# A change to a kernel

A Trainium2 kernel in raw Bass. Each change is traced through the code before it is run; then its result is given, and at the end why.

## The inputs

From the reference program:

~~~python
kernel_name = 'mk_gnn_preln_d2_gnn_r8_50a306'
~~~

The reference program's inputs, by name, type and shape:

~~~text
x: float32 [6250, 128]
src: int32 [106250]
dst: int32 [106250]
edge_attr_128: float32 [106250, 128]
L0_gnn_lin_w: float32 [3, 128, 128]
L0_gnn_lin_b: float32 [3, 128]
L0_gnn_linl_w: float32 [3, 128, 128]
L0_gnn_linl_b: float32 [3, 128]
L0_gnn_linr_w: float32 [3, 128, 128]
L0_gnn_ln_g: float32 [2, 128]
L0_gnn_ln_b: float32 [2, 128]
L1_gnn_msg_w1: float32 [384, 128]
L1_gnn_msg_b1: float32 [128]
L1_gnn_msg_w2: float32 [128, 128]
L1_gnn_msg_b2: float32 [128]
L1_gnn_upd_w1: float32 [256, 128]
L1_gnn_upd_b1: float32 [128]
L1_gnn_upd_w2: float32 [128, 128]
L1_gnn_upd_b2: float32 [128]
~~~

## The kernel

This version passes the check below. Parts that the changes do not touch are left out, as marked.

~~~python
from contextlib import ExitStack
import numpy as np
import concourse.bass as bass
from concourse import mybir
N, D, E = 6250, 128, 106250
P = 128
NT = -(-N // P)
NPAD = NT * P
K = 8
GE = P * K
RING = 4
NG = RING * (-(-E // (GE * RING)))
# ... lines 13 to 16 left out
BW = TB * P
assert NB * TB == NT
EPS = 1e-5
TW = 8
BN = 256
NC = EPAD // P
NCOL = NC + 8
PAIRS = NPAD // (2 * TW)
# ... lines 25 to 30 stand in the diff
F32, BF16, I32, F16 = mybir.dt.float32, mybir.dt.bfloat16, mybir.dt.int32, mybir.dt.float16
ALU, ACT, AX = mybir.AluOpType, mybir.ActivationFunctionType, mybir.AxisListType
C_IOTA, C_BASE, C_NODE, C_ID, C_END = 0, P, P + NT, P + 2 * NT, 2 * P + 2 * NT
MATS = ["lin0", "lin1", "lin2", "wl0", "wl1", "wl2", "wr0", "wr1", "wr2",
        "m_src", "m_dst", "m_edge", "m_w2", "u_x", "u_agg", "u_w2"]
ROWS = ["lin_b0", "lin_b1", "lin_b2", "wl_b0", "wl_b1", "wl_b2", "m_b1", "m_b2", "u_b2"]
# ... lines 37 to 39 left out
def gnn_kernel(nc, x, src, dst, src_c, dst_c, dst_t, dst_g, dst_r, edge_attr, consts, codes, bases,
               mats, rows, cols, out):
    ctx = ExitStack()
    with ctx:
        def sb(name, shape, dt=F32):
            return ctx.enter_context(nc.sbuf_tensor(name, shape, dt))
        def sem(name):
            return ctx.enter_context(nc.semaphore(name))
# ... lines 48 to 54 stand in the diff
        con = sb("con", [P, C_END])
        iota = sb("iota", [P, CODES], F16)
        mat = sb("mat", [P, len(MATS), D])
        col = sb("col", [P, len(COLS)])
        row_parts = sb("row_parts", [P, len(ROWS), D], BF16)
        row_sum = sb("row_sum", [P, P], BF16)
        ub2 = sb("ub2", [P, D])
        ones = sb("ones", [P, P], BF16)
# ... lines 63 to 66 left out
        ends_i = sb("ends_i", [NG, 3, K], I32)
        ends_f = sb("ends_f", [NG, 3, K])
        win_m = sb("win_m", [NG, 2], I32)
        win_s = sb("win_s", [NG, 2], I32)
        win = sb("win", [1, NG, 4], I32)
# ... lines 72 to 85 stand in the diff
        ea = [buf[:, i * GE:(i + 1) * GE] for i in range(2)]
        eat = buf[:, 2 * GE:3 * GE]
# ... lines 88 to 90 left out
        urelu_b = small[:, 0:4, :].rearrange("p t f -> p (t f)")[:, 0:BW]
        flat = rows_g[:, :, :, :].rearrange("p r k f -> p (r k f)")
# ... lines 93 to 108 stand in the diff
        rstd = sb("rstd", [P, 2])
        tmp = tab[1][:, :, :].rearrange("p a n -> p (a n)").bitcast(F32)
# ... lines 111 to 127 left out
        odd = slot[0][0:1, 5 * TCOL:6 * TCOL]
        first_f = slot[0][0:1, 0:PAIRS]
        end_f = [slot[0][0:1, i * PAIRS:(i + 1) * PAIRS] for i in (1, 2)]
        steps = own_h[:, 0:14 * 2 * PAIRS].rearrange("p (j t) -> p j t", j=14)
        def pb(name):
# ... lines 133 to 144 stand in the diff
        in_con, in_row, in_mat = sem("in_con"), sem("in_row"), sem("in_mat")
        in_ends, in_edges = sem("in_ends"), sem("in_edges")
        in_x = [sem(f"in_x{b}") for b in range(NB)]
        row_split, rows_split = sem("row_split"), sem("rows_split")
        ready, chain = sem("ready"), sem("chain")
        ends_made, ends_out, ends_in = sem("ends_made"), sem("ends_out"), sem("ends_in")
        scanned, turned_ends, ends_kept = sem("scanned"), sem("turned_ends"), sem("ends_kept")
        stepped, counted, spans = sem("stepped"), sem("counted"), sem("spans")
        b_stats, b_std, b_rstd, b_norm = sem("b_stats"), sem("b_std"), sem("b_rstd"), sem("b_norm")
# ... lines 154 to 162 stand in the diff
        averaged, projected, measured, rooted = (sem(n) for n in ("averaged", "projected", "measured", "rooted"))
        normed, flipped, feat_made, lin_made = (sem(n) for n in ("normed", "flipped", "feat_made", "lin_made"))
# ... lines 165 to 171 stand in the diff
        in_dst, cnt_in, cleared = sem("in_dst"), sem("cnt_in"), sem("cleared")
        x1_in, final_out = sem("x1_in"), sem("final_out")
        idx_in = [sem(f"idx_in{s}") for s in range(RING)]
        gathered = [sem(f"gathered{s}") for s in range(RING)]
        passed = sem("passed")
        e_hot, e_summed, e_added = sem("e_hot"), sem("e_summed"), sem("e_added")
        ea_in = [sem("ea_in0"), sem("ea_in1")]
        dt_in = [sem("dt_in0"), sem("dt_in1")]
        turned, eat_made, hot_t, q_added = sem("turned"), sem("eat_made"), sem("hot_t"), sem("q_added")
        m_done, m_sum, m_relu, msg_used = sem("m_done"), sem("m_sum"), sem("m_relu"), sem("msg_used")
        u_mean, u_proj, u_bias, u_agg, u_prod, u_sum, u_relu, u_out, u_sb = (
            sem("u_" + n) for n in ("mean", "proj", "bias", "agg", "prod", "sum", "relu", "out", "sb"))
        M = {k: mat[:, i, :] for i, k in enumerate(MATS)}
        R = {k: row_parts[:, i, :] for i, k in enumerate(ROWS)}
        C = {k: col[:, i:i + 1] for i, k in enumerate(COLS)}
        ident = con[:, C_ID:C_ID + P]
        def tile(t, i):
            return t[:, bass.ds(i * P, P)]
# ... lines 190 to 197 left out
        def dsts(t, u, w):
            return t[:, bass.ds(u * BN, w)]
        class Step:
# ... lines 201 to 208 left out
            def then(self):
                return Step(self.g + 1, self.like + 1, False)
            def ended(self, lead):
                return self.g + (lead + 1)
            def turn(self):
                return (self.g - (self.par - 2)) * 8
        LEAD = 2
        LAST = Step(3 * NBK - 1, 3 * NBK - 1)
        def run_steps(eng, do):
# ... lines 218 to 224 stand in the diff
                    do(Step(g, g))
        class Windows:
# ... lines 227 to 234 left out
            def load(self, j):
                for i, r in enumerate(self.old):
                    self.eng.reg_mov(r, self.now[4 * (RING - 3 + i // 3) + i % 3])
                self.eng.load(self.now, win[0:1, bass.ds(j * RING, RING), :].rearrange("o g c -> o (g c)"))
            def regs(self, s):
                return self.now[4 * s:4 * s + 3] if s >= 0 else self.old[3 * (s + 3):3 * (s + 3) + 3]
            def of(self, s):
# ... lines 242 to 250 left out
        class Pairs:
            def __init__(self, eng, name):
                self.eng = eng
                self.r = [eng.alloc_register(f"{name}_span{i}") for i in range(8)]
                self.ext = eng.alloc_register(f"{name}_ext")
                self.over = eng.alloc_register(f"{name}_over")
                eng.reg_mov(self.ext, 0)
            def load(self, pair):
                self.eng.load(self.r, span[0:1, bass.ds(pair, 4), :].rearrange("o t c -> o (t c)"))
            def load_one(self, pair):
                self.eng.load(self.r[0:2], span[0:1, bass.ds(pair, 1), :].rearrange("o t c -> o (t c)"))
            def first(self, i):
                return self.eng.snap(self.r[2 * i], min_val=0, max_val=NC)
            def end(self, i):
                return self.eng.snap(self.r[2 * i + 1], min_val=2, max_val=NC + 2)
            def count(self):
                return self.eng.snap(self.ext, min_val=0, max_val=1 << 20)
            def used(self):
                self.eng.reg_add(self.ext, self.ext, 1)
            def load_over(self):
                self.eng.load([self.over], over[0:1, 0:1])
            def is_over(self):
                return self.eng.snap(self.over, min_val=0, max_val=1)
# ... lines 274 to 291 left out
        def _(sp):
# ... lines 293 to 297 left out
            sp.dma_start(con[:, :], consts).then_inc(in_con, 16)
            sp.dma_start(iota[:, :], codes).then_inc(in_con, 16)
            sp.dma_start(base, bases).then_inc(in_con, 16)
            sp.dma_start(row[:, :, :], rows.partition_broadcast(P)).then_inc(in_row, 16)
# ... lines 302 to 312 left out
            def load_adj(s):
                n = s.then()
                sp.wait_ge(summed_up, s.g)
                if s.like == NBK - 1:
# ... lines 317 to 343 stand in the diff
                if NBK - 1 <= s.like < 3 * NBK - 1:
                    load_adj(s)
# ... lines 346 to 354 stand in the diff
                else:
                    sp.wait_ge(kept, s.u + 1)
                    sp.dma_start(node_rows(x1_dram, s.u, s.w), tiles(keep[:, 0:s.w])).then_inc(x1_out, 16)
                    sp.wait_ge(staged, s.u + 1)
                    sp.dma_start(node_rows(table, s.u, s.w), tiles(stage[:, 0:s.w])).then_inc(tab_out, 16)
            run_steps(sp, steps_of)
            store(LAST)
            sp.wait_ge(summed_up, 3 * NBK)
            sp.wait_ge(averaged, LAST.ended(LEAD))
            def group_loads(j, s, again):
                g = j * RING + s
                if again:
                    sp.wait_ge(gathered[s], j * 16 * K)
                    sp.sem_inc(passed, 1)
                sp.dma_start(idx[:, s, :], src[:, bass.ds(g * K, K)]).then_inc(idx_in[s], 16)
                sp.wait_ge(turned, g + 1)
                sp.sem_inc(passed, 1)
# ... lines 372 to 375 left out
                sp.sem_inc(passed, 1)
                sp.dma_start(dtb[s % 2], dst_t[bass.ds(g, 1), :].partition_broadcast(P)).then_inc(dt_in[s % 2], 16)
# ... lines 378 to 384 left out
        def _(pool):
            pool.sem_inc(m_relu, RING)
            pool.wait_ge(ends_made, 1)
            pool.dma_start(ends_dram.rearrange("r (g k) -> g r k", k=K), ends_f[:, :, :]).then_inc(ends_out, 16)
            pool.wait_ge(ends_out, 16)
            pool.dma_start(ends[:, :, 0:NC], ends_dram.rearrange("(o r) c -> o r c", o=1)).then_inc(ends_in, 16)
# ... lines 391 to 404 stand in the diff
            pool.wait_ge(tab_out, 16 * (NBK + 1))
            with pool.Fori(0, SUPER) as j:
                for s in range(RING):
                    pool.wait_ge(m_relu, j * RING + s + 1)
                    pool.wait_ge(idx_in[s], (j + 1) * 16)
                    pool.sem_inc(passed, 1)
# ... lines 411 to 416 left out
        def _(pe):
            w = Windows(pe, "pe")
            pairs = Pairs(pe, "pe")
# ... lines 420 to 430 left out
            def mm(at, lhs, rhs, start, stop):
                return nc.tensor.matmul(at, lhs, rhs, start=start, stop=stop, skip_group_check=True)
# ... lines 433 to 439 left out
            def lin_block(b):
# ... lines 441 to 445 left out
                acc = (ps_h, ps_x)[b % 2]
# ... lines 447 to 482 left out
            pe.wait_ge(spans, 2)
            pairs.load_over()
            def make_pair(pair, i):
# ... lines 486 to 492 stand in the diff
                    if pair == 0:
                        pe.wait_ge(b_split, NB)
                    if pair >= 2:
                        pe.wait_ge(evac, pair - 1)
                else:
                    pe.wait_ge(evac, pair - 1)
# ... lines 499 to 501 left out
                with pe.If(pairs.first(r) + 2 < pairs.end(r)):
                    with pe.Fori(pairs.first(r) + 2, pairs.end(r)):
                        pe.wait_ge(ext_hot, pairs.count() + 1)
                        mm(at[0], ext_lo[:, 0, :], ext_mov[:, 0, :], False, True)
                        mm(at[1], ext_lo[:, 1, :], ext_mov[:, 1, :], False, True).then_inc(ext_used, 1)
                        pairs.used()
                mm(at[1], lo[:, r, 3 * P:4 * P], mov[:, r, 2, :], False, True).then_inc(built, 1)
            def sum_tile(s, t):
# ... lines 510 to 519 stand in the diff
                        pe.wait_ge(up_kept, s.prev.u + 2)
# ... lines 521 to 564 stand in the diff
            def feed(s):
                l = s.layer
# ... lines 567 to 579 left out
            def steps_of(s):
                if s.layer == 0:
                    pe.wait_ge(evac, (s.g + 1) * PB if s.w == BN else PAIRS)
                else:
                    pe.wait_ge(adj_in[s.par], (s.g - (NBK - 1 - s.par)) * 8)
                pe.wait_ge(averaged, s.g + LEAD - 1)
                if s.like == 0:
                    pe.wait_ge(b_split, NB)
                after = {3: project, 7: flip, 10: feed} if s.pairs == PB else {1: project, 3: flip, 5: feed}
                if s.makes:
                    per = -(-(NT - 1) // s.pairs)
                    for i in range(s.pairs):
                        make_pair((s.g + 1) * PB + i, i)
                        for t in range(i * per, min((i + 1) * per, NT - 1)):
                            sum_tile(s, t)
                        if s.prev and i in after:
# ... lines 596 to 606 stand in the diff
                sum_tile(s, NT - 1).then_inc(summed_up, 1)
            for i in range(PB):
                make_pair(i, i)
            run_steps(pe, steps_of)
            project(LAST)
            flip(LAST)
            feed(LAST)
# ... lines 614 to 622 left out
            def sum_visits(window, rows_of, rows_sem, rows_value):
                pe.wait_ge(rows_sem, rows_value)
                pe.sem_inc(passed, 1)
# ... lines 626 to 646 left out
            def edge_products(m, s):
                acc = ps_m[s % 2]
# ... lines 649 to 653 left out
            def node_products(s):
                acc = ps_m[s % 2]
# ... lines 656 to 716 left out
        def _(act):
# ... lines 718 to 726 left out
            def feat_block(b):
                act.wait_ge(b_turn, b + 1)
                nc.scalar.activation(blk(x_all, b), ps_t[:, 0:BW], ACT.Relu).then_inc(b_feat, 1)
# ... lines 730 to 734 left out
            for b in range(NB):
# ... lines 736 to 738 left out
                if b == 1:
                    act.wait_ge(turned_ends, 1)
                    nc.scalar.activation(edge_cols, ps_b[:, 0:14], ACT.Copy).then_inc(ends_kept, 1)
# ... lines 742 to 745 left out
            act.wait_ge(xt_out, 16 * NB)
            def keep_pair(pair, i, par, again):
# ... lines 748 to 757 stand in the diff
                    .then_inc(rooted, 1)
            def features(s):
                act.wait_ge(flipped, s.g + 1)
                if s.layer < 2:
                    act.wait_ge(feat_out, (s.g + 1) * 16)
                    nc.scalar.activation(feat[:, 0:s.w], ps_turn[:, 0:s.w], ACT.Identity,
                                         bias=C[f"b{s.layer}"], scale=C[f"g{s.layer}"]).then_inc(feat_made, 1)
                else:
                    nc.scalar.activation(feat[:, 0:s.w], ps_turn[:, 0:s.w], ACT.Relu).then_inc(feat_made, 1)
            def first_part(s):
                act.wait_ge(lin_made, s.g + 1)
                part = dsts(tab[(s.layer + 1) % 2][:, 0, :], s.u, s.w)
                if s.layer < 2:
                    nc.scalar.activation(part, ps_lin[:, 0:s.w], ACT.Relu).then_inc(part_made, 1)
                else:
                    act.wait_ge(tab_out, (s.u + 1) * 16)
                    nc.scalar.activation(stage[:, 0:s.w], ps_lin[:, 0:s.w], ACT.Copy).then_inc(staged, 1)
# ... lines 775 to 782 stand in the diff
                        keep_pair((s.g + 1) * PB + i, i, 1 - s.par, again)
# ... lines 784 to 797 stand in the diff
            def eat_group(m):
                act.wait_ge(turned, m + 3)
                act.wait_ge(m_done, m + 2)
                nc.scalar.activation(eat, ps_t[:, :], ACT.Copy).then_inc(eat_made, 1)
# ... lines 802 to 806 left out
            def update_load(b):
                act.wait_ge(u_agg, b + 1)
                act.sem_inc(passed, 1)
                act.dma_start(tiles(blk(cnt, b)), dram_blk(x1_dram, b)).then_inc(x1_in, 16)
# ... lines 811 to 813 left out
            def update_store(b):
                act.wait_ge(u_sb, b + 1)
                act.sem_inc(passed, 1)
# ... lines 817 to 852 left out
        def _(dve):
            w = Windows(dve, "dve")
            pairs = Pairs(dve, "dve")
# ... lines 856 to 862 left out
            prev = dve.alloc_register("dve_prev")
            leftover = dve.alloc_register("dve_left")
            for r in (visit, qvisit, prev, leftover):
                dve.reg_mov(r, 0)
            dve.sem_inc(e_added, 2)
# ... lines 868 to 875 stand in the diff
            for i in range(3):
                dve.memset(row_sum[32 * i:32 * i + 1, :], 1.0)
            dve.memset(ends, MANY)
# ... lines 879 to 884 stand in the diff
            dve.wait_ge(in_ends, 32)
            by_chunk = [t.rearrange("g (k e) -> g k e", e=P) for t in (dst_g_sb, dst_r_sb)]
# ... lines 887 to 901 left out
            def norm_block(b):
                at = slice(b * TB, (b + 1) * TB)
                dve.wait_ge(b_std, b + 1)
                dve.reciprocal(rstd_b[:, at], std_b[:, at]).then_inc(b_rstd, 1)
# ... lines 906 to 914 left out
            def split_block(b):
                acc = (ps_h, ps_x)[b % 2][:, 0:BW]
                part = [blk(tab[0][:, i, :], b) for i in range(3)]
# ... lines 918 to 920 left out
                dve.tensor_tensor(part[2], rest_b, part[1], ALU.subtract).then_inc(b_split, 1)
            def edge_codes():
                dve.wait_ge(in_edges, 32)
                at, of = two_i, slice(1, NC + 1)
# ... lines 925 to 930 stand in the diff
                link(dve.tensor_scalar(at, src_i, P - 1, None, ALU.bitwise_and))
                link(dve.tensor_tensor(line[:, of], line[:, of], at, ALU.add))
# ... lines 933 to 945 left out
            def step_chunks(r):
                if r == 0:
                    dve.wait_ge(in_con, 48)
# ... lines 949 to 989 left out
            dve.wait_ge(spans, 2)
# ... lines 991 to 995 left out
            def make_hot(pair, i):
                if i % 4 == 0:
                    pairs.load(pair)
                r = i % 4
# ... lines 1000 to 1010 stand in the diff
                with dve.If(first + 2 < pairs.end(r)):
                    with dve.Fori(first + 2, pairs.end(r)) as c:
                        make_further(c, pair * 2, 2)
            def make_further(c, t, n):
# ... lines 1015 to 1021 stand in the diff
                dve.wait_ge(ext_rel, e + 1)
                for k in range(n):
                    last = make_lo(ext_lo[:, k, :], 0, k, 4)
                last.then_inc(ext_hot, 1)
                pairs.used()
            def make_left(s):
                with dve.If(0 < pairs.is_over()):
                    with dve.Fori(0, s.w // (2 * TW)) as p:
                        pairs.load_one(s.u * PB + p)
                        for j in range(2):
                            with dve.Fori(pairs.first(0) + j, pairs.end(0) + j) as c:
# ... lines 1033 to 1044 stand in the diff
                    at[0] += 1
# ... lines 1046 to 1072 stand in the diff
                dve.sem_inc(passed, 1)
                for h in range(n):
                    last = dve.bn_aggr(mv[:, h, :], st6[:, h, :])
                last.then_inc(measured, 1)
                if s.layer == 2:
                    dve.wait_ge(x1_out, (s.u + 1) * 16)
                    for h in range(n):
                        c = slice(h * P, (h + 1) * P)
# ... lines 1081 to 1087 stand in the diff
                then(dve.reciprocal(rstd[:, 0:n], std[:, 0:n]))
                for h in range(n):
                    c = slice(h * P, (h + 1) * P)
                    last = dve.tensor_scalar(y[:, c], z[:, c], mv[:, h, 0:1], rstd[:, h:h + 1],
# ... lines 1092 to 1098 stand in the diff
                    then(dve.scalar_tensor_tensor(rest[:, 0:s.w], ps_lin[:, 0:s.w], 0.0, part[0],
                                                  ALU.max, ALU.subtract))
                else:
                    then(dve.tensor_tensor(rest[:, 0:s.w], ps_proj[:, 0:s.w], part[0], ALU.subtract))
                then(dve.tensor_scalar(part[1], rest[:, 0:s.w], 1.0, None, ALU.mult))
                dve.tensor_tensor(part[2], rest[:, 0:s.w], part[1], ALU.subtract).then_inc(split, 1)
            def group_windows():
# ... lines 1106 to 1108 left out
                dve.tensor_scalar(win_s[:, 1:2], win_s[:, 1:2], 1.0, None, ALU.add).then_inc(win_made, 1)
                dve.wait_ge(in_dst, 16)
                link(dve.tensor_copy(dst_f[:, :], dst_f[:, :].bitcast(I32)))
            def window_ends():
# ... lines 1113 to 1115 left out
                while step < NG:
                    link(dve.tensor_tensor(least[:, 1 - at, 0:P], least[:, at, 0:P], least[:, at, step:step + P],
                                           ALU.min))
# ... lines 1119 to 1133 stand in the diff
                    split_parts(s.prev)
                if s.like == NBK:
                    group_windows()
                if s.like == 2 * NBK:
                    window_ends()
                make_left(s)
# ... lines 1140 to 1146 stand in the diff
            dve.wait_ge(cleared, 1)
            dve.wait_ge(cnt_in, 16)
            dve.wait_ge(win_done, 1)
            dve.wait_ge(split, LAST.ended(LEAD))
            def add_last(v):
# ... lines 1152 to 1155 left out
                dve.tensor_tensor(a, a, ps_a[:, bass.ds((v + 1) % 2, 1), 0:P], ALU.add).then_inc(e_added, 1)
            def hot_visits(window, g):
                with dve.Fori(*window) as n:
                    v = dve.snap(visit, min_val=1, max_val=1 << 20)
                    dve.wait_ge(e_summed, v + 1)
                    dve.scalar_tensor_tensor(
# ... lines 1162 to 1165 left out
                        ALU.add, ALU.is_equal).then_inc(e_hot, 1)
# ... lines 1167 to 1229 left out
def kernel(x, src, dst, edge_attr_128, L0_gnn_lin_w, L0_gnn_lin_b, L0_gnn_linl_w, L0_gnn_linl_b, L0_gnn_linr_w,
# ... lines 1231 to 1241 left out
    srcs, dsts = flat_src.reshape(NG, P, K), flat_dst.reshape(NG, P, K)
# ... lines 1243 to 1249 left out
    lin, wl, wr = (np.asarray(a).transpose(0, 2, 1) for a in (L0_gnn_lin_w, L0_gnn_linl_w, L0_gnn_linr_w))
# ... lines 1251 to 1280 left out
~~~

## The check

Each version is built for the chip and then run in the instruction-level simulator with its race detector on. The run must end, and the outputs must be finite and agree with the reference within bounds. A version can fail by a data race, a semaphore race, a deadlock, NaN or inf, wrong values, a read of memory that it has not written, or a refusal by the build. The simulator fills memory that was never written with NaN and refuses most reads of bytes that still belong to an earlier tile. The race detector takes semaphore waits and drains, with what follows from them, as order. Queue order serves between TensorE's matmuls and transposes, except in the row-tile case below; on another engine it does not order a compute instruction's write after an earlier compute instruction's read, whatever the distance. It also counts as data races, when nothing orders them, two engines on one PSUM bank and 32-partition quadrant, reads included; two matmuls from different row tiles of one tiling mode into one bank and quadrant; and two Pool instructions in which different Q7 cores both read or both write the same 16 partitions, the cores being counted from each operand's start partition. A wait on an engine's compute instruction covers its earlier compute instructions. Most reads of SBUF or PSUM bytes last written under another tensor's name are refused, padding included.

## Change 1, to the kernel above

~~~diff
--- before.py
+++ after.py
@@ -25,6 +25,7 @@
 PB = BN // (2 * TW)
 NBK = -(-NPAD // BN)
 CODES = NT * TW
+WIDE = CODES + TW
 TCOL = 896
 FULL = E // P
 MANY = 1e6
@@ -48,7 +49,7 @@
         table = nc.dram_tensor("table", (NPAD, D), F32).ap()
         x1_dram = nc.dram_tensor("x1_dram", (NPAD, D), F32).ap()
         xt_dram = nc.dram_tensor("xt_dram", (P, NPAD), F32).ap()
-        rc_dram = nc.dram_tensor("rc_dram", (1, NPAD), F32).ap()
+        rc_dram = nc.dram_tensor("rc_dram", (NT, P), F32).ap()
         win_dram = nc.dram_tensor("win_dram", (NG, 2), I32).ap()
         ends_dram = nc.dram_tensor("ends_dram", (3, NC), F32).ap()
         adj_dram = nc.dram_tensor("adj_dram", (NBK, P, NT, BN), BF16).ap()
@@ -72,14 +73,14 @@
         least = sb("least", [1, 2, 2 * P])
         over_f = sb("over_f", [1, 2])
         over = sb("over", [1, 1], I32)
-        ring = sb("ring", [P, 2, NT, BN], BF16)
+        ring = sb("ring", [P, 2, NT + 1, BN], BF16)
         tab = [sb("tab0", [P, 3, NPAD], BF16), sb("tab1", [P, 3, NPAD], BF16)]
         own = sb("own", [P, NPAD])
         rows_g = sb("rows_g", [P, RING, K, D])
         idx = sb("idx", [P, RING, K], I32)
         onehot = sb("onehot", [P, 2, K, P])
         small = sb("small", [P, 13, BN])
-        slot = [ring[:, i, :, :].rearrange("p s n -> p (s n)").bitcast(F32) for i in range(2)]
+        slot = [ring[:, i, 0:NT, :].rearrange("p s n -> p (s n)").bitcast(F32) for i in range(2)]
         agg, cnt = slot
         q_parts = tab[1]
         buf = tab[0][:, :, :].rearrange("p a n -> p (a n)").bitcast(F32)
@@ -93,16 +94,21 @@
         code, line = flat[:, 0:NCOL], flat[:, NCOL:2 * NCOL]
         base = flat[:, 2 * NCOL:2 * NCOL + 2 * PAIRS]
         span = flat[0:1, 2 * NCOL + 2 * PAIRS:2 * NCOL + 4 * PAIRS].bitcast(I32).rearrange("o (t c) -> o t c", c=2)
+        place = flat[:, 2 * NCOL + 4 * PAIRS:3 * NCOL + 4 * PAIRS]
         own_h = own[:, :].bitcast(BF16)
         lo = own_h[:, 0:4 * 512].rearrange("p (s c) -> p s c", s=4)
-        mov = own_h[:, 4 * 512:4 * 512 + 12 * CODES].rearrange("p (s k c) -> p s k c", s=4, k=3)
+        mov = own_h[:, 4 * 512:4 * 512 + 12 * WIDE].rearrange("p (s k c) -> p s k c", s=4, k=3)
         rel = sb("rel", [P, 5, 4])
         ext = onehot[:, :, :, :].rearrange("p s k n -> p (s k n)").bitcast(BF16)
         ext_lo = ext[:, 0:256].rearrange("p (s c) -> p s c", s=2)
-        ext_mov = ext[:, 256:256 + 2 * CODES].rearrange("p (s c) -> p s c", s=2)
-        left = ext[:, 256 + 2 * CODES:256 + 3 * CODES]
-        mean, z, y, feat, rest, keep, stage, *two = (small[:, i, :] for i in range(13))
-        res, xin, rc = two[0:2], two[2:4], two[4:6]
+        ext_mov = ext[:, 256:256 + 2 * WIDE].rearrange("p (s c) -> p s c", s=2)
+        left = ext[:, 256 + 2 * WIDE:256 + 3 * WIDE]
+        left_all = ext[:, 256 + 3 * WIDE:256 + 3 * WIDE + BN]
+        z, y, feat, rest, keep, stage, root, *two = (small[:, i, :] for i in range(11))
+        res, xin = two[0:2], two[2:4]
+        total = small[:, 11:13, :].rearrange("p a n -> p (a n)")[:, 0:BN + 2]
+        rc = sb("rc", [P, NT + 1])
+        degree = sb("degree", [P, 2])
         st6 = sb("st6", [P, 2, 6])
         mv = sb("mv", [P, 2, 2])
         std = sb("std", [P, 2])
@@ -133,12 +139,13 @@
             return ctx.enter_context(nc.psum_tensor(name, [P, GE], F32))
         ps_h, ps_t, ps_x, ps_b = pb("ps_h"), pb("ps_t"), pb("ps_x"), pb("ps_b")
         HB = GE // 2
-        sums = [ps_h[:, 0:BN], ps_h[:, HB:HB + BN]]
-        counts = [ps_h[:, BN:2 * BN], ps_h[:, HB + BN:HB + 2 * BN]]
+        sums = [ps_h[:, i * HB:i * HB + BN] for i in range(2)]
+        degrees = [ps_h[:, i * HB + BN:i * HB + BN + 2] for i in range(2)]
+        totals = [ps_h[:, i * HB:i * HB + BN + 2] for i in range(2)]
         ps_pair = [ps_x, ps_b]
         ps_proj, ps_lin = ps_t[:, 0:BN], ps_t[:, BN:2 * BN]
         ps_turn, ps_up = ps_t[:, HB:HB + BN], ps_t[:, HB + BN:HB + 2 * BN]
-        ps_left = ps_t[:, HB:HB + CODES]
+        ps_left = ps_t[:, HB:HB + WIDE]
         ps_m = [ps_x, ps_b]
         ps_u = {1: ps_x, 2: ps_b, 3: ps_x}
         ps_a = ps_h[:, :].rearrange("p (s c) -> p s c", s=2)
@@ -154,9 +161,9 @@
         b_turn, b_feat, b_lin, b_part, b_split = (sem(n) for n in ("b_turn", "b_feat", "b_lin", "b_part", "b_split"))
         xt_out = sem("xt_out")
         hot, built, evac = sem("hot"), sem("built"), sem("evac")
-        rel_made = sem("rel_made")
+        pooled = sem("pooled")
         ext_hot, ext_used, ext_rel = sem("ext_hot"), sem("ext_used"), sem("ext_rel")
-        left_sum, left_made = sem("left_sum"), sem("left_made")
+        left_sum, left_less, left_made = sem("left_sum"), sem("left_less"), sem("left_made")
         adj_out = [sem("adj_out0"), sem("adj_out1")]
         adj_in = [sem("adj_in0"), sem("adj_in1")]
         summed_up = sem("summed_up")
@@ -165,7 +172,8 @@
         part_made, split, kept, staged, up_kept = (sem(n) for n in ("part_made", "split", "kept", "staged", "up_kept"))
         within = [sem(f"within{i}") for i in range(3)]
         xin_in = [sem("xin_in0"), sem("xin_in1")]
-        rc_in, rc_out = [sem("rc_in0"), sem("rc_in1")], [sem("rc_out0"), sem("rc_out1")]
+        root_made, root_kept = sem("root_made"), sem("root_kept")
+        rc_made, rc_turned, rc_kept, rc_out = sem("rc_made"), sem("rc_turned"), sem("rc_kept"), sem("rc_out")
         res_in = [sem("res_in0"), sem("res_in1")]
         feat_out, tab_out, x1_out = sem("feat_out"), sem("tab_out"), sem("x1_out")
         win_made, win_out, win_in, win_done = sem("win_made"), sem("win_out"), sem("win_in"), sem("win_done")
@@ -218,7 +226,7 @@
             for l in range(3):
                 a, b = l * NBK + 1, (l + 1) * NBK - 2
                 do(Step(a - 1, a - 1))
-                with eng.Fori(0, (b - a) // 2) as i:
+                with nc.Fori(0, (b - a) // 2, engines=[eng.engine], hint_back_edge=True) as i:
                     for d in range(2):
                         do(Step(i * 2 + (a + d), a + 2 + d))
                 for g in (b, b + 1):
@@ -317,27 +325,18 @@
                     sp.wait_ge(adj_out[1], 16 * (NBK // 2))
                 if s.like == NBK:
                     sp.wait_ge(adj_out[0], 16 * (NBK // 2 + 1))
-                sp.dma_start(ring[:, n.par, :, 0:n.w],
+                sp.dma_start(ring[:, n.par, 0:NT, 0:n.w],
                              adj_dram[bass.ds(n.u, 1), :, :, 0:n.w].rearrange("b p s n -> (b p) s n")) \
                     .then_inc(adj_in[n.par], 16)
             def steps_of(s):
                 if s.layer == 0:
                     sp.wait_ge(evac, (s.g + 1) * PB if s.w == BN else PAIRS)
                     sp.dma_start(adj_dram[bass.ds(s.u, 1), :, :, 0:s.w].rearrange("b p s n -> (b p) s n"),
-                                 ring[:, s.par, :, 0:s.w]).then_inc(adj_out[s.par], 16)
+                                 ring[:, s.par, 0:NT, 0:s.w]).then_inc(adj_out[s.par], 16)
                 sp.wait_ge(projected, s.g + LEAD - 1)
                 if s.layer > 0:
                     sp.wait_ge(feat_out, (s.g - NBK + 2) * 16)
                 sp.dma_start(xin[s.par][:, 0:s.w], dsts(xt_dram, s.u, s.w)).then_inc(xin_in[s.par], 16)
-                if s.layer > 0:
-                    if s.first and s.layer == 1:
-                        sp.wait_ge(rc_out[0], 16 * (NBK // 2 + 1))
-                        sp.wait_ge(rc_out[1], 16 * (NBK // 2 + 1))
-                    if s.like == 2 * NBK - 1:
-                        sp.wait_ge(rc_out[0], 16 * (NBK // 2 + 2))
-                    sp.wait_ge(averaged, s.g + LEAD - 1)
-                    sp.dma_start(rc[s.par][:, 0:s.w], dsts(rc_dram, s.u, s.w).partition_broadcast(P)
-                                 .rearrange("p o n -> p (o n)")).then_inc(rc_in[s.par], 16)
                 if s.layer == 2:
                     sp.wait_ge(measured, s.g + LEAD - 1)
                     sp.dma_start(tiles(res[s.par][:, 0:s.w]), node_rows(x, s.u, s.w)).then_inc(res_in[s.par], 16)
@@ -346,9 +345,6 @@
                 if s.prev:
                     store(s.prev)
             def store(s):
-                if s.layer == 0:
-                    sp.wait_ge(averaged, s.ended(LEAD))
-                    sp.dma_start(dsts(rc_dram, s.u, s.w), rc[s.par][0:1, 0:s.w]).then_inc(rc_out[s.par], 16)
                 if s.layer < 2:
                     sp.wait_ge(feat_made, s.g + 1)
                     sp.dma_start(dsts(xt_dram, s.u, s.w), feat[:, 0:s.w]).then_inc(feat_out, 16)
@@ -391,14 +387,35 @@
             pool.wait_ge(in_row, 16)
             split_rows(pool, slice(1, len(ROWS)), rows_split)
             pool.dma_start(dst_f[:, :].bitcast(I32), dst).then_inc(in_dst, 16)
+            pairs = Pairs(pool, "pool")
+            pool.wait_ge(in_con, 48)
+            pool.wait_ge(spans, 2)
+            def place_pair(pair, i):
+                if i % 4 == 0:
+                    pairs.load(pair)
+                r = i % 4
+                if not isinstance(pair, int) or pair >= 4:
+                    pool.wait_ge(built, pair - 3)
+                first = pairs.first(r)
+                pool.tensor_tensor(rel[:, r, 0:3], line[:, bass.ds(first, 3)],
+                                   base[:, bass.ds(pair * 2, 1)].broadcast_to([P, 3]), ALU.subtract) \
+                    .then_inc(pooled, 1)
+            def place_block(pair, n):
+                for i in range(n):
+                    place_pair(pair + i, i)
+            place_block(0, PB)
+            with nc.Fori(1, NBK - 1, engines=[pool.engine]) as b:
+                place_block(b * PB, PB)
+            place_block((NBK - 1) * PB, PAIRS - (NBK - 1) * PB)
+            pool.wait_ge(rc_kept, 1)
+            pool.dma_start(rc_dram, stage[0:NT, 0:P]).then_inc(rc_out, 16)
             pool.wait_ge(win_made, 1)
             pool.dma_start(win_dram, win_s[:, :]).then_inc(win_out, 16)
             pool.wait_ge(win_out, 16)
             pool.dma_start(win[:, :, 0:2], win_dram.rearrange("(o g) c -> o g c", o=1)).then_inc(win_in, 16)
             pool.wait_ge(summed_up, 3 * NBK - 1)
-            pool.wait_ge(rc_out[0], 16 * (NBK // 2 + 2))
-            pool.wait_ge(rc_out[1], 16 * (NBK // 2 + 1))
-            pool.dma_start(cnt, rc_dram.partition_broadcast(P).rearrange("p o n -> p (o n)")).then_inc(cnt_in, 16)
+            pool.wait_ge(rc_out, 16)
+            pool.dma_start(cnt, rc_dram.rearrange("t p -> (t p)").partition_broadcast(P)).then_inc(cnt_in, 16)
             pool.wait_ge(summed_up, 3 * NBK)
             pool.memset(agg, 0.0).then_inc(cleared, 1)
             pool.wait_ge(averaged, LAST.ended(LEAD))
@@ -486,7 +503,7 @@
                 if i % 4 == 0:
                     pairs.load(pair)
                 acc = ps_pair[i % 2]
-                at = [acc[:, 0:CODES], acc[:, HB:HB + CODES]]
+                at = [acc[:, 0:WIDE], acc[:, HB:HB + WIDE]]
                 r = i % 4
                 pe.wait_ge(hot, pair + 1)
                 if isinstance(pair, int):
@@ -510,10 +527,11 @@
                 rhs = ring[:, s.par, t, 0:s.w]
                 for part in range(3):
                     last = mm(sums[s.par][:, 0:s.w], tab[s.layer % 2][:, part, t * P:(t + 1) * P], rhs,
-                              t == 0 and part == 0, t == NT - 1 and part == 2 and s.layer > 0)
-                if s.layer == 0:
-                    last = mm(counts[s.par][:, 0:s.w], ones[:, :], rhs, False, t == NT - 1)
+                              t == 0 and part == 0, t == NT - 1 and part == 2)
                 return last
+            def sum_degrees(s, of):
+                for h in range(s.w // P):
+                    mm(degrees[s.par][:, h:h + 1], of[:, h * P:(h + 1) * P], ones[:, 0:1], False, False)
             def sum_left(s):
                 with pe.If(0 < pairs.is_over()):
                     if s.layer == 2 and s.prev.layer == 2:
@@ -521,44 +539,44 @@
                         pe.sem_inc(passed, 1)
                     with pe.Fori(0, s.w // (2 * TW)) as p:
                         pairs.load_one(s.u * PB + p)
-                        for j in range(2):
-                            def visit_col():
-                                pe.wait_ge(ext_hot, pairs.count() + 1)
-                            visit_col()
+                        with pe.Fori(0, 2) as j:
+                            pe.wait_ge(ext_hot, pairs.count() + 1)
                             mm(ps_left, ext_lo[:, 0, :], ext_mov[:, 0, :], True, False).then_inc(ext_used, 1)
                             pairs.used()
                             with pe.Fori(pairs.first(0) + (j + 1), pairs.end(0) + j):
-                                visit_col()
+                                pe.wait_ge(ext_hot, pairs.count() + 1)
                                 mm(ps_left, ext_lo[:, 0, :], ext_mov[:, 0, :], False, True).then_inc(ext_used, 1)
                                 pairs.used()
                             n = pe.snap(leftover, min_val=0, max_val=1 << 20)
                             mm(ps_left[0:1, 0:1], zeros[0:1, 0:1], zeros[0:1, 0:1], False, True) \
                                 .then_inc(left_sum, 1)
                             pe.wait_ge(left_made, n + 1)
+                            pe.sem_inc(passed, 1)
                             at = p * (2 * TW) + j * TW
-                            for t in range(NT):
-                                rhs = left[:, t * TW:(t + 1) * TW]
+                            with pe.Fori(0, NT) as t:
                                 for part in range(3):
-                                    mm(sums[s.par][:, bass.ds(at, TW)],
-                                       tab[s.layer % 2][:, part, t * P:(t + 1) * P], rhs, False, False)
-                                if s.layer == 0:
-                                    mm(counts[s.par][:, bass.ds(at, TW)], ones[:, :], rhs, False, False)
+                                    mm(sums[s.par][:, bass.ds(at, TW)], tile(tab[s.layer % 2][:, part, :], t),
+                                       left[:, bass.ds(t * TW, TW)], False, False)
                             pe.reg_add(leftover, leftover, 1)
+                    if s.layer == 0:
+                        sum_degrees(s, left_all)
             def project(s):
                 l = s.layer
-                pe.wait_ge(averaged, s.ended(LEAD))
+                halves_of = [slice(h * P, (h + 1) * P) for h in range(s.w // P)]
                 pe.wait_ge(xin_in[s.par], s.turn())
                 pe.wait_ge(split, s.g + LEAD)
-                for h in range(s.w // P):
-                    at, c = ps_proj[:, h * P:(h + 1) * P], slice(h * P, (h + 1) * P)
-                    mm(at, mean[:, c], M[f"wl{l}"], True, False)
-                    mm(at, xin[s.par][:, c], M[f"wr{l}"], False, False)
-                    last = mm(at, row_sum[:, :], R[f"wl_b{l}"], False, True)
+                if l == 2:
+                    pe.wait_ge(up_kept, s.u + 1)
+                for c in halves_of:
+                    mm(ps_up[:, c], xin[s.par][:, c], M[f"wr{l}"], True, False)
+                    last = mm(ps_up[:, c], row_sum[:, :], R[f"wl_b{l}"], False, True)
+                last.then_inc(root_made, 1)
+                pe.wait_ge(averaged, s.ended(LEAD))
+                for c in halves_of:
+                    last = mm(ps_proj[:, c], total[:, c], M[f"wl{l}"], True, True)
                 last.then_inc(projected, 1)
             def flip(s):
                 pe.wait_ge(normed, s.g + 1)
-                if s.layer == 2:
-                    pe.wait_ge(up_kept, s.u + 1)
                 for h in range(s.w // P):
                     last = nc.tensor.transpose(ps_turn[:, h * P:(h + 1) * P], y[:, h * P:(h + 1) * P], ident)
                 last.then_inc(flipped, 1)
@@ -596,11 +614,16 @@
                             after[i](s.prev)
                 else:
                     for t in range(NT - 1):
+                        if s.like == NBK and t == 40:
+                            pe.wait_ge(rc_made, NBK + 1)
+                            nc.tensor.transpose(ps_left[0:NT, 0:P], rc[:, 0:NT], ident).then_inc(rc_turned, 1)
                         if s.first and t == NT - 3:
                             pe.wait_ge(split, s.g + LEAD - 1)
                         sum_tile(s, t)
                         if t in (8, 24, 36):
                             {8: project, 24: flip, 36: feed}[t](s.prev)
+                if s.layer == 0:
+                    sum_degrees(s, ring[:, s.par, NT, :])
                 sum_left(s)
                 if s.first:
                     pe.wait_ge(split, s.g + LEAD)
@@ -748,10 +771,21 @@
                 if i == 0 and again is not None:
                     act.wait_ge(adj_out[par], again)
                 act.wait_ge(built, pair + 1)
-                got = ps_pair[i % 2][:, :].rearrange("p (k c) -> p k c", k=2)[:, :, 0:CODES]
+                got = ps_pair[i % 2][:, :].rearrange("p (k c) -> p k c", k=2)[:, :, 0:WIDE]
                 nc.scalar.activation(
                     ring[:, par, :, i * 2 * TW:(i + 1) * 2 * TW].rearrange("p s (k t) -> p s k t", k=2),
                     got.rearrange("p k (s t) -> p s k t", t=TW), ACT.Copy).then_inc(evac, 1)
+            def collect(s):
+                n = BN + s.w // P if s.layer == 0 else s.w
+                act.wait_ge(summed_up, s.g + 1)
+                act.wait_ge(projected, s.g + LEAD)
+                if s.layer == 0:
+                    act.wait_ge(rc_made, s.g + 1)
+                nc.scalar.activation(total[:, 0:n], totals[s.par][:, 0:n], ACT.Copy).then_inc(averaged, 1)
+            def keep_root(s):
+                act.wait_ge(root_made, s.g + 1)
+                act.wait_ge(measured, s.g + LEAD)
+                nc.scalar.activation(root[:, 0:s.w], ps_up[:, 0:s.w], ACT.Copy).then_inc(root_kept, 1)
             def spread(s):
                 act.wait_ge(measured, s.ended(LEAD))
                 nc.scalar.activation(std[:, 0:s.w // P], mv[:, 0:s.w // P, 1], ACT.Sqrt, bias=eps[:, 0:1]) \
@@ -775,8 +809,8 @@
                     nc.scalar.activation(part, ps_proj[:, 0:s.w], ACT.Copy).then_inc(part_made, 1)
                     nc.scalar.activation(dsts(own, s.u, s.w), ps_up[:, 0:s.w], ACT.Copy).then_inc(up_kept, 1)
             def steps_of(s):
-                after = {5: spread, 8: features, 11: first_part} if s.pairs == PB else \
-                    {2: spread, 4: features, 5: first_part}
+                after = {2: collect, 3: keep_root, 5: spread, 8: features, 11: first_part} if s.pairs == PB else \
+                    {0: collect, 1: keep_root, 2: spread, 4: features, 5: first_part}
                 if s.makes:
                     for i in range(s.pairs):
                         again = (s.g + 1 - (1 - s.par)) * 8 if s.like else None
@@ -784,14 +818,22 @@
                         if s.prev and i in after:
                             after[i](s.prev)
                 elif s.prev:
+                    collect(s.prev)
+                    keep_root(s.prev)
                     spread(s.prev)
                     features(s.prev)
                     first_part(s.prev)
+                if s.like == NBK:
+                    act.wait_ge(rc_turned, 1)
+                    nc.scalar.activation(stage[0:NT, 0:P], ps_left[0:NT, 0:P], ACT.Copy).then_inc(rc_kept, 1)
                 if s.like == 2 * NBK:
+                    act.wait_ge(rc_out, 16)
                     act.wait_ge(feat_out, (2 * NBK + 1) * 16)
             for i in range(PB):
                 keep_pair(i, i, 0, None)
             run_steps(act, steps_of)
+            collect(LAST)
+            keep_root(LAST)
             spread(LAST)
             features(LAST)
             first_part(LAST)
@@ -868,8 +910,8 @@
             dve.sem_inc(m_sum, 2)
             for s in (averaged, measured, split):
                 dve.sem_inc(s, LEAD)
-            for s in (*rc_out, x1_out):
-                dve.sem_inc(s, 16)
+            dve.sem_inc(x1_out, 16)
+            dve.sem_inc(rc_made, 1)
             dve.memset(zeros[:, :], 0.0)
             dve.memset(ones[:, :], 1.0)
             link(dve.memset(row_sum[:, :], 0.0))
@@ -879,6 +921,8 @@
             dve.memset(sign[:, 0:1], 2.0 * TW)
             dve.memset(sign[:, 1:2], -2.0 * TW)
             dve.memset(flat[:, 0:2 * NCOL], -1.0)
+            dve.memset(place, -1.0)
+            dve.memset(rc[:, :], 1.0)
             dve.memset(win[:, :, :], 0)
             dve.memset(least[:, :, :], float(NT))
             dve.memset(eps[:, :], EPS).then_inc(ready, 1)
@@ -925,6 +969,7 @@
                 link(dve.tensor_scalar(at, src_i, 7, 3, ALU.arith_shift_right, ALU.logical_shift_left))
                 link(dve.tensor_copy(code[:, of], at))
                 link(dve.tensor_scalar(at, dst_i, TW - 1, None, ALU.bitwise_and))
+                dve.tensor_copy(place[:, of], at)
                 link(dve.tensor_tensor(code[:, of], code[:, of], at, ALU.add))
                 link(dve.tensor_scalar(at, dst_i, 3, 7, ALU.arith_shift_right, ALU.logical_shift_left))
                 link(dve.tensor_copy(line[:, of], at))
@@ -1000,11 +1045,15 @@
                 if not isinstance(pair, int) or pair >= 4:
                     dve.wait_ge(built, pair - 3)
                 first = pairs.first(r)
-                dve.tensor_scalar(rel[:, r, 0:3], line[:, bass.ds(first, 3)], base[:, bass.ds(pair * 2, 1)], None,
-                                  ALU.subtract).then_inc(rel_made, 1)
                 for k in range(3):
-                    dve.tensor_scalar(mov[:, r, k, :], iota[:, :], code[:, bass.ds(first + k, 1)], None, ALU.is_equal)
-                dve.wait_ge(rel_made, pair + 1)
+                    dve.tensor_scalar(mov[:, r, k, 0:CODES], iota[:, :], code[:, bass.ds(first + k, 1)], None,
+                                      ALU.is_equal)
+                dve.tensor_tensor(mov[:, r, :, CODES:WIDE],
+                                  con[:, C_IOTA:C_IOTA + TW].rearrange("p (a t) -> p a t", a=1)
+                                  .broadcast_to([P, 3, TW]),
+                                  place[:, bass.ds(first, 3)].rearrange("p (k a) -> p k a", a=1)
+                                  .broadcast_to([P, 3, TW]), ALU.is_equal)
+                dve.wait_ge(pooled, pair + 1)
                 make_lo(lo[:, r, 0:P], 0, 0, r)
                 make_lo(lo[:, r, P:3 * P], 0, 1, r)
                 make_lo(lo[:, r, 3 * P:4 * P], P, 2, r).then_inc(hot, 1)
@@ -1015,7 +1064,10 @@
                 e = pairs.count()
                 dve.wait_ge(ext_used, e + 1)
                 for k in range(n):
-                    dve.tensor_scalar(ext_mov[:, k, :], iota[:, :], code[:, bass.ds(c + k, 1)], None, ALU.is_equal)
+                    dve.tensor_scalar(ext_mov[:, k, 0:CODES], iota[:, :], code[:, bass.ds(c + k, 1)], None,
+                                      ALU.is_equal)
+                    dve.tensor_scalar(ext_mov[:, k, CODES:WIDE], con[:, C_IOTA:C_IOTA + TW],
+                                      place[:, bass.ds(c + k, 1)], None, ALU.is_equal)
                     last = dve.tensor_scalar(rel[:, 4, k:k + 1], line[:, bass.ds(c + k, 1)],
                                              base[:, bass.ds(t + k, 1)], None, ALU.subtract)
                 last.then_inc(ext_rel, 1)
@@ -1033,12 +1085,21 @@
                                 make_further(c, (s.u * PB + p) * 2 + j, 1)
                             n = dve.snap(leftover, min_val=0, max_val=1 << 20)
                             dve.wait_ge(left_sum, n + 1)
-                            dve.tensor_tensor(left.rearrange("p (s t) -> p s t", t=TW),
-                                              ps_left.rearrange("p (s t) -> p s t", t=TW),
-                                              ring[:, s.par, :, bass.ds(p * (2 * TW) + j * TW, TW)],
-                                              ALU.subtract).then_inc(left_made, 1)
+                            place_of = p * (2 * TW) + j * TW
+                            m = NT + 1 if s.layer == 0 else NT
+                            less = dve.tensor_tensor(
+                                left[:, 0:m * TW].rearrange("p (s t) -> p s t", t=TW),
+                                ps_left[:, 0:m * TW].rearrange("p (s t) -> p s t", t=TW),
+                                ring[:, s.par, 0:m, bass.ds(place_of, TW)], ALU.subtract)
+                            if s.layer == 0:
+                                less.then_inc(left_less, 1)
+                                dve.wait_ge(left_less, n + 1)
+                                dve.tensor_scalar(left_all[:, bass.ds(place_of, TW)], left[:, CODES:WIDE], 1.0, None,
+                                                  ALU.mult).then_inc(left_made, 1)
+                            else:
+                                less.then_inc(left_made, 1)
                             dve.reg_add(leftover, leftover, 1)
-            LINKS = (7, 5, 5)
+            LINKS = (7, 6, 6)
             def links_of(s, before):
                 at = [before]
                 def then(ins):
@@ -1046,27 +1107,26 @@
                     ins.then_inc(within[s.layer], 1)
                     dve.wait_ge(within[s.layer], s.u * LINKS[s.layer] + at[0])
                 return then
-            def average(s):
+            def measure(s):
                 then = links_of(s, 0)
-                got, r = sums[s.par][:, 0:s.w], rc[s.par][:, 0:s.w]
-                dve.wait_ge(summed_up, s.g + 1)
+                n = s.w // P
                 if s.layer == 0:
-                    dve.wait_ge(rc_out[s.par], s.turn())
-                    then(dve.tensor_scalar(r, counts[s.par][:, 0:s.w], 0.5, None, ALU.max))
-                    then(dve.reciprocal(r, r))
-                else:
-                    dve.wait_ge(rc_in[s.par], (s.g - (NBK - 1 - s.par)) * 8)
-                dve.wait_ge(projected, s.g + LEAD)
-                dve.tensor_tensor(mean[:, 0:s.w], got, r, ALU.mult).then_inc(averaged, 1)
-            def measure(s):
-                then = links_of(s, 2 if s.layer == 0 else 0)
-                n = s.w // P
+                    dve.wait_ge(averaged, s.ended(LEAD))
+                    then(dve.tensor_scalar(degree[:, 0:n], total[:, BN:BN + n], 0.5, None, ALU.max))
+                    dve.reciprocal(rc[:, bass.ds(s.u * 2, n)], degree[:, 0:n]).then_inc(rc_made, 1)
+                    dve.wait_ge(rc_made, s.g + 2)
                 dve.wait_ge(projected, s.ended(LEAD))
+                dve.wait_ge(root_kept, s.g + 1)
+                for h in range(n):
+                    c = slice(h * P, (h + 1) * P)
+                    last = dve.scalar_tensor_tensor(z[:, c], ps_proj[:, c], rc[:, bass.ds(s.u * 2 + h, 1)],
+                                                    root[:, c], ALU.mult, ALU.add)
+                then(last)
                 if s.layer < 2:
-                    then(dve.tensor_scalar(z[:, 0:s.w], ps_proj[:, 0:s.w], 0.0, None, ALU.max))
+                    then(dve.tensor_scalar(z[:, 0:s.w], z[:, 0:s.w], 0.0, None, ALU.max))
                 else:
                     dve.wait_ge(res_in[s.par], (s.g - (2 * NBK - 2 + s.par)) * 8)
-                    then(dve.tensor_tensor(z[:, 0:s.w], ps_proj[:, 0:s.w], res[s.par][:, 0:s.w], ALU.add))
+                    then(dve.tensor_tensor(z[:, 0:s.w], z[:, 0:s.w], res[s.par][:, 0:s.w], ALU.add))
                 for h in range(n):
                     last = dve.bn_stats(st6[:, h, :], z[:, h * P:(h + 1) * P])
                 then(last)
@@ -1081,7 +1141,7 @@
                         last = dve.tensor_tensor(keep[:, c], z[:, c], ub2[:, :], ALU.add)
                     last.then_inc(kept, 1)
             def normalise(s):
-                then = links_of(s, 4 if s.layer == 0 else 2)
+                then = links_of(s, 4 if s.layer == 0 else 3)
                 n = s.w // P
                 dve.wait_ge(measured, s.ended(LEAD))
                 dve.wait_ge(rooted, s.g + 1)
@@ -1092,7 +1152,7 @@
                                              ALU.subtract, ALU.mult)
                 last.then_inc(normed, 1)
             def split_parts(s):
-                then = links_of(s, 5 if s.layer == 0 else 3)
+                then = links_of(s, 5 if s.layer == 0 else 4)
                 part = [dsts(tab[(s.layer + 1) % 2][:, i, :], s.u, s.w) for i in range(3)]
                 dve.wait_ge(part_made, s.g + 1)
                 if s.layer < 2:
@@ -1119,15 +1179,13 @@
                     step, at = 2 * step, 1 - at
                 dve.tensor_copy(win[:, :, 2], least[:, at, 0:NG]).then_inc(win_done, 1)
             def steps_of(s):
-                after = {2: average, 5: measure, 7: normalise} if s.pairs == PB else \
-                    {0: average, 2: measure, 3: normalise}
+                after = {5: measure, 7: normalise} if s.pairs == PB else {2: measure, 3: normalise}
                 if s.makes:
                     for i in range(s.pairs):
                         make_hot((s.g + 1) * PB + i, i)
                         if s.prev and i in after:
                             after[i](s.prev)
                 else:
-                    average(s.prev)
                     measure(s.prev)
                     normalise(s.prev)
                 if s.prev:
@@ -1140,7 +1198,6 @@
             for i in range(PB):
                 make_hot(i, i)
             run_steps(dve, steps_of)
-            average(LAST)
             measure(LAST)
             normalise(LAST)
             split_parts(LAST)
~~~

### Trace

1. Hunks in order.
- WIDE = 400, beside CODES = 392. `rc_dram` becomes (49, 128).
- `ring` gets a 50th row, and `slot` keeps rows 0:49. New `place` in `flat`; `mov`, `ext_mov` and `left` widen; new `left_all`, `root`, `total`, `rc`, `degree`.
- PSUM: `sums`, `degrees` and `totals` in ps_h; `ps_left` is 400 wide in ps_t.
- Semaphores: `pooled`, `left_less`, `root_made`, `root_kept`, `rc_made`, `rc_turned`, `rc_kept`, `rc_out`.
- Loops use `nc.Fori`. SP loses the rc traffic. Pool makes `rel`, stores rc and loads `cnt`.
- PE: degree matmuls, a rolled leftover loop, a split `project`, and a transpose of `rc` in step NBK. ACT: `collect`, `keep_root` and a copy of the transpose.
- DVE: place columns, `measure` with a per-partition scale, new LINKS, `average` removed.

2. Sizes. NT = 49, NPAD = 6272, PAIRS = 392, NBK = 25 (last block 128 wide, 8 pairs), NCOL = 840. `place` ends at 3·840 + 4·392 = 4088 of `flat`'s 4096. `mov` ends at 2048 + 4800 = 6848 of 12544. `left_all` ends at 256 + 1200 + 256 = 1712 of 4096. `total` is 258 of 512 columns. `small` uses indices 0 to 10 plus 11:13. Growth is 1024 + 200 + 8 bytes. Some allocations are left out, so no total can be formed.

3. Are the place columns ordered? `dve.tensor_copy(place[:, of], at)` reads `at` after the link on its writer. The linked code add follows it, and that wait covers the copy before `at` is rewritten. The memset of -1 covers column 0 and the tail.

4. Pool `rel`. `place_pair` waits `built, pair - 3` before reusing row r, which covers DVE's reads of pair-4, since the built matmul waited for `hot`. DVE waits `pooled, pair + 1`. Pool works in SBUF only. Blocks are 16, then 23 × 16, then 8 pairs: 392 in all.

5. Degree sums. The t = 0, part 0 matmul starts the bank and clears its bits over the 2 KiB bank. The matmuls into columns 256 and 257 come later with start False, so they overwrite and then add, as the Trainium skill's PSUM page states for has_written. `summed_up` rides on the later NT-1 tile. Row NT of `ring` is filled by the 50-row copy in `keep_pair`. In block 24 `collect` reads 257 columns; 128:256 hold values from block 22, written and unused.

6. `total` reuse. `collect(s)` waits `projected, s.g + LEAD` and, in layer 0, `rc_made, s.g + 1`. With the initial 1, that value means block s-1's degree was read. Block 25 writes columns 0:256 only, apart from the degrees. PE's reuse of bank par waits `averaged, s.g + LEAD - 1`, which is collect(s-2). Closed.

7. LINKS. Layer 0: degree, z, relu, stats = 4, normalise 5, split 6 and 7. Layers 1 and 2: three, then 4, then 5 and 6. The values (7, 6, 6) and offsets 4/3 and 5/4 agree.

8. `root`. `keep_root(s)` waits `root_made` and `measured, s.g + LEAD`, so measure(s-1) has read the old root. `measure` waits `root_kept, s.g + 1`. `flip(s)` writes ps_turn, in the same bank as ps_up, after `normed`, which follows root_kept. In layer 2 `project` waits `up_kept, s.u + 1` before ps_up is written. Ordered.

9. The rc transpose. In step 25 at t = 40 PE waits `rc_made, NBK + 1` = 26 (1 + 25 blocks) and writes ps_left[0:49, 0:128], ps_t columns 512:640, the second bank, quadrants 0 and 1. ACT, at the end of its step 25, runs `act.wait_ge(rc_turned, 1)` and reads that region, incrementing `rc_kept`. Who waits on rc_kept? Only Pool: `pool.wait_ge(rc_kept, 1)`. What keeps PE off the bank until that read ends?

10. PE after the transpose: tiles 40 to 48 of step 25, with `split` waits of s.g + 1 = 26 and s.g + LEAD = 27. The value 27 is 2 + 25 increments, so split(24). That follows `part_made` of block 24, which ACT issues before the copy. `sum_left(25)` waits on DVE semaphores only, if it runs. Step 26 then waits `adj_in` (SP, gated by summed_up) and `averaged, 27`, met by collect(24), also before the copy on ACT.

11. At t = 8 of step 26 PE calls project(25). Its first waits are `xin_in[1]` and `split, s.g + LEAD` = 27. SP's xin load for block 25 waits `projected` 26 and `feat_out` 32, neither behind the copy. Then `mm(ps_up[:, c], xin..., True, False)` writes ps_t columns 768:1024: the same second bank, all four quadrants.

12. Could the later `pe.wait_ge(averaged, s.ended(LEAD))` = 28 order it? It is met by collect(25), which ACT runs after the copy, but the wait stands after the root matmuls. In the old order of `project` it came first. Nor does `up_kept` help, since it applies to l == 2 only. Feed(24), whose body is partly left out, ran at t = 36, before the transpose. So no chain leads from ACT's read to PE's ps_up write.

13. The columns differ (512:640 against 768:1024), but the Trainium skill's PSUM page says two engines on one bank and 32-partition quadrant collide even at disjoint columns. Some fifty matmuls usually separate the two in time, but distance is not order, and the race detector works from waits.

14. Remaining places. `stage` receives the rc copy; Pool stores it, and ACT waits `rc_out, 16` at like 2·NBK, before layer 2 writes `stage`. The `cnt` load waits `rc_out, 16` and `summed_up` 74, so ring slot 0 is free after block 74's load if its reads are done, as the printed wait stood before. `left_less` orders the left_all copy, and PE waits `left_made`. The rolled `Fori` over j and t uses register offsets in SBUF and PSUM columns, in range at 48·8 + 8 = 392.

15. Weighing. Arithmetic, counts and capacities hold where printed, and no cycle of waits appears. The break found is the second bank of ps_t between ACT's rc_kept copy in step 25 and PE's root matmuls of project(25) in step 26, missing on every schedule. The forecast is a data race of the PSUM bank kind; values would probably be right otherwise.

Verdict before the run: it fails with a data race (chance of passing: 9 in 100).

### Result

The version failed with a data race.

~~~text
PsumBankConflict: PSUM bank conflict (core 0): PE WRITE(ps_t) and the earlier Activation READ(ps_t) both use PSUM bank 3, partitions 0-31, and nothing orders them: the earlier instruction is Activation instruction #540 and engine PE is only synchronized with Activation instructions through #539.
Prior Instruction I-11015 : ACT Activation wait:S[rc_turned]>=1 out=[dt.float32@small_set+1280:[[3328, 49], [1, 128]]] in=[dt.float32@ps_t_set+512:[[1024, 49], [1, 128]], 0, 1, 0] func=ActivationFunctionType.Copy  update:S[rc_kept]++1
Current Instruction I-6092 :  PE Matmult wait:S[split]>=R[PE_tmp_6056] out=[dt.float32@ps_t_set+768:[[1024, 128], [1, 128]]] in=[dt.float32@mat_set+896:[[2048, 128], [1, 128]], dt.float32@small_set+2560:[[3328, 128], [1, 128]]] start_tensor_calc=True stop_tensor_calc=False tile_size=(128, 128) tile_position=(0, 0) 
~~~

## Trying a fix

Steps 9 to 13 found this fault: the earlier ACT read at ps_t+512 is the `rc_kept` copy, and PE's write at ps_t+768 is the root matmul of `project` on block 25. PE needs a `rc_kept` wait; it belongs before `sum_left(s)`, since that call may write `ps_left` too.

~~~diff
--- before.py
+++ after.py
@@ -625,4 +625,6 @@
                 if s.layer == 0:
                     sum_degrees(s, ring[:, s.par, NT, :])
+                if s.like == NBK:
+                    pe.wait_ge(rc_kept, 1)
                 sum_left(s)
                 if s.first:
~~~

The wait puts ACT's copy before every later PE write to that bank, in `sum_left(25)` and in step 26. No cycle shows: before the copy ACT needs block 24's chain and `rc_turned`, all of which PE issues earlier in step 25. `rc_kept` rises once, and Pool's wait stays valid. The risk left is a fault in layers 1 and 2, or in lines left out, that this one hid. Chance of passing: 77 in 100.

The patched version passed the check.

The patched version passed; it was not run on a chip. The patch cures the fault and keeps the whole change. It rules out any overlap of the copy with tile 48 and the next step's first tiles. Moving the `averaged` wait first in `project` would leave `sum_left(25)` uncovered; whether the check enters that branch is not shown. In the forecast, "all of which PE issues earlier in step 25" is false: block 24's `summed_up` comes in step 24.

## Why change 1 failed

The deciding rule, in the check and the Trainium skill's PSUM page, is one bank and 32-partition quadrant, whatever the columns. Before the change there was no `rc` copy, and `project` waited for `averaged` first and wrote only `ps_proj`, in the other bank.

The PSUM page makes such an overlap a real collision on trn2, with wrong reads and an error status. Here about 54 sum matmuls lie between transpose and write, so whether the two would overlap on a chip is unclear; it was not tried.

The trace in hindsight. The forecast was right, and steps 9 to 13 decided it.

Step 14 is false in "ring slot 0 is free after block 74's load". `agg, cnt = slot` makes `cnt` slot 1, and `summed_up` at 74 means blocks 0 to 73 are summed; block 73 is the last user of slot 1, while block 74 uses slot 0.

Step 12 leaned on `feed`, partly left out, and rightly placed it at t = 36, before the transpose. The patched version passes the check, which closes the question of space that step 2 left open.

To carry over. When a change adds a PSUM access or moves one across a wait, find for each access of another engine to that bank and 32-partition quadrant the chain of waits that orders the two, even where the columns differ and even where both only read.
